# Final combine and output tail: outputs loaded back in quarters, residual preloaded into PSUM for the last two images, eviction shared by two engines

A Trainium2 kernel in raw Bass, reviewed for correctness before it was run.

## The reference

~~~python
import numpy as np
import jax
import jax.numpy as jnp
def _softmax(x, axis=-1):
    return jax.nn.softmax(x, axis=axis)
def _gelu(x):
    return jax.nn.gelu(x, approximate=True)
def _silu(x):
    return jax.nn.silu(x)
def _sigmoid(x):
    return jax.nn.sigmoid(x)
def _layernorm(x, axis=-1, eps=1e-05):
    m = jnp.mean(x, axis=axis, keepdims=True)
    v = jnp.var(x, axis=axis, keepdims=True)
    return (x - m) / jnp.sqrt(v + eps)
def _scatter_add(tgt, idx, src, axis=0):
    return tgt.at[idx].add(src)
def _segment_sum(src, seg, n):
    return jax.ops.segment_sum(src, seg, n)
kernel_name = 'mk_metaformer_d1_conv_nchw512_r4_4e329b'
def setup_inputs(seed: int=0):
    np.random.seed(seed)
    _w = jnp.asarray
    def _rec_inputs():
        import jax
        import jax.numpy as jnp
        _gk = jax.random.key(seed)
        x = -0.000125 + 0.9999 * jax.random.normal(jax.random.fold_in(_gk, 1), (4, 128, 32, 32), jnp.float32)
        return x
    x = _rec_inputs()
    def _L0_conv_setup():
        import jax, jax.numpy as jnp
        import numpy as np
        CH = 128
        CI = CH // 4
        DILS = (1, 4, 8, 12)
        GN_GROUPS = 32
        def conv2d(x, w, dil=1, pad=0):
            return jax.lax.conv_general_dilated(x, w, window_strides=(1, 1), padding=[(pad, pad), (pad, pad)], rhs_dilation=(dil, dil), dimension_numbers=('NCHW', 'OIHW', 'NCHW'))
        def group_norm(x, gamma, beta, groups=GN_GROUPS, eps=1e-05):
            N, C, H, W = x.shape
            xg = x.reshape(N, groups, C // groups, H, W)
            mu = jnp.mean(xg, axis=(2, 3, 4), keepdims=True)
            var = jnp.var(xg, axis=(2, 3, 4), keepdims=True)
            xn = ((xg - mu) * jax.lax.rsqrt(var + eps)).reshape(N, C, H, W)
            return xn * gamma[None, :, None, None] + beta[None, :, None, None]
        def dyn_branch(xd, w_cat, d):
            f = jax.nn.softmax(conv2d(xd, w_cat, dil=d, pad=d), axis=1)
            N, C, H, W = xd.shape
            xp = jnp.pad(xd, ((0, 0), (0, 0), (d, d), (d, d)))
            out = jnp.zeros_like(xd)
            k = 0
            for i in range(3):
                for j in range(3):
                    out = out + xp[:, :, i * d:i * d + H, j * d:j * d + W] * f[:, k:k + 1]
                    k += 1
            return out
        key = jax.random.key(seed)
        ks = jax.random.split(key, 16)
        s = 0.05
        return {'x': jax.random.normal(ks[0], (4, CH, 32, 32), jnp.float32), 'w_scale1': jax.random.normal(ks[1], (CI, CH, 1, 1), jnp.float32) * s, 'gn1_g': jnp.ones((CI,), jnp.float32), 'gn1_b': jnp.zeros((CI,), jnp.float32), 'w_cata': jax.random.normal(ks[2], (9, CI, 3, 3), jnp.float32) * s, 'w_catb': jax.random.normal(ks[3], (9, CI, 3, 3), jnp.float32) * s, 'w_catc': jax.random.normal(ks[4], (9, CI, 3, 3), jnp.float32) * s, 'w_catd': jax.random.normal(ks[5], (9, CI, 3, 3), jnp.float32) * s, 'w_scale2': jax.random.normal(ks[6], (CI, 5 * CI, 1, 1), jnp.float32) * s, 'gn2_g': jnp.ones((CI,), jnp.float32), 'gn2_b': jnp.zeros((CI,), jnp.float32), 'w_scale3': jax.random.normal(ks[7], (CH, CI, 1, 1), jnp.float32) * s, 'gn3_g': jnp.ones((CH,), jnp.float32), 'gn3_b': jnp.zeros((CH,), jnp.float32)}
    _L0_conv_all = _L0_conv_setup()
    _L0_conv_in = {k: v for k, v in _L0_conv_all.items() if k in ('w_scale1', 'gn1_g', 'gn1_b', 'w_cata', 'w_catb', 'w_catc', 'w_catd', 'w_scale2', 'gn2_g', 'gn2_b', 'w_scale3', 'gn3_g', 'gn3_b')}
    del _L0_conv_all
    def _L0_ffn_setup():
        import jax, jax.numpy as jnp
        import numpy as np
        B, S, D = (8, 512, 128)
        E, K, H = (8, 2, 512)
        key = jax.random.key(seed)
        ks = jax.random.split(key, 6)
        scale = 0.02
        return {'x': jax.random.normal(ks[0], (B, S, D), dtype=jnp.float32), 'gate_w': jax.random.normal(ks[1], (E, D), dtype=jnp.float32) * scale, 'w1': jax.random.normal(ks[2], (E, H, D), dtype=jnp.float32) * scale, 'b1': jax.random.normal(ks[3], (E, H), dtype=jnp.float32) * scale, 'w2': jax.random.normal(ks[4], (E, D, H), dtype=jnp.float32) * scale, 'b2': jax.random.normal(ks[5], (E, D), dtype=jnp.float32) * scale}
    _L0_ffn_all = _L0_ffn_setup()
    _L0_ffn_in = {k: v for k, v in _L0_ffn_all.items() if k in ('gate_w', 'w1', 'b1', 'w2', 'b2')}
    del _L0_ffn_all
    return {'x': x, 'L0_conv_w_scale1': _L0_conv_in['w_scale1'], 'L0_conv_gn1_g': _L0_conv_in['gn1_g'], 'L0_conv_gn1_b': _L0_conv_in['gn1_b'], 'L0_conv_w_cata': _L0_conv_in['w_cata'], 'L0_conv_w_catb': _L0_conv_in['w_catb'], 'L0_conv_w_catc': _L0_conv_in['w_catc'], 'L0_conv_w_catd': _L0_conv_in['w_catd'], 'L0_conv_w_scale2': _L0_conv_in['w_scale2'], 'L0_conv_gn2_g': _L0_conv_in['gn2_g'], 'L0_conv_gn2_b': _L0_conv_in['gn2_b'], 'L0_conv_w_scale3': _L0_conv_in['w_scale3'], 'L0_conv_gn3_g': _L0_conv_in['gn3_g'], 'L0_conv_gn3_b': _L0_conv_in['gn3_b'], 'L0_ffn_gate_w': _L0_ffn_in['gate_w'], 'L0_ffn_w1': _L0_ffn_in['w1'], 'L0_ffn_b1': _L0_ffn_in['b1'], 'L0_ffn_w2': _L0_ffn_in['w2'], 'L0_ffn_b2': _L0_ffn_in['b2']}
def reference(x, L0_conv_w_scale1, L0_conv_gn1_g, L0_conv_gn1_b, L0_conv_w_cata, L0_conv_w_catb, L0_conv_w_catc, L0_conv_w_catd, L0_conv_w_scale2, L0_conv_gn2_g, L0_conv_gn2_b, L0_conv_w_scale3, L0_conv_gn3_g, L0_conv_gn3_b, L0_ffn_gate_w, L0_ffn_w1, L0_ffn_b1, L0_ffn_w2, L0_ffn_b2):
    import jax
    import jax.numpy as jnp
    def _L0_conv_ref(x, w_scale1, gn1_g, gn1_b, w_cata, w_catb, w_catc, w_catd, w_scale2, gn2_g, gn2_b, w_scale3, gn3_g, gn3_b):
        import jax, jax.numpy as jnp
        import numpy as np
        CH = 128
        CI = CH // 4
        DILS = (1, 4, 8, 12)
        GN_GROUPS = 32
        def conv2d(x, w, dil=1, pad=0):
            return jax.lax.conv_general_dilated(x, w, window_strides=(1, 1), padding=[(pad, pad), (pad, pad)], rhs_dilation=(dil, dil), dimension_numbers=('NCHW', 'OIHW', 'NCHW'))
        def group_norm(x, gamma, beta, groups=GN_GROUPS, eps=1e-05):
            N, C, H, W = x.shape
            xg = x.reshape(N, groups, C // groups, H, W)
            mu = jnp.mean(xg, axis=(2, 3, 4), keepdims=True)
            var = jnp.var(xg, axis=(2, 3, 4), keepdims=True)
            xn = ((xg - mu) * jax.lax.rsqrt(var + eps)).reshape(N, C, H, W)
            return xn * gamma[None, :, None, None] + beta[None, :, None, None]
        def dyn_branch(xd, w_cat, d):
            f = jax.nn.softmax(conv2d(xd, w_cat, dil=d, pad=d), axis=1)
            N, C, H, W = xd.shape
            xp = jnp.pad(xd, ((0, 0), (0, 0), (d, d), (d, d)))
            out = jnp.zeros_like(xd)
            k = 0
            for i in range(3):
                for j in range(3):
                    out = out + xp[:, :, i * d:i * d + H, j * d:j * d + W] * f[:, k:k + 1]
                    k += 1
            return out
        xd = jax.nn.relu(group_norm(conv2d(x, w_scale1), gn1_g, gn1_b))
        outs = [dyn_branch(xd, w, d) for w, d in zip((w_cata, w_catb, w_catc, w_catd), DILS)]
        cat = jnp.concatenate([xd] + outs, axis=1)
        y = jax.nn.relu(group_norm(conv2d(cat, w_scale2), gn2_g, gn2_b))
        y = jax.nn.relu(group_norm(conv2d(y, w_scale3), gn3_g, gn3_b))
        return y
    def _L0_ffn_ref(x, gate_w, w1, b1, w2, b2):
        import jax, jax.numpy as jnp
        import numpy as np
        B, S, D = (8, 512, 128)
        E, K, H = (8, 2, 512)
        batch, seq, dim = x.shape
        x_flat = x.reshape(-1, dim)
        T = x_flat.shape[0]
        gate_logits = x_flat @ gate_w.T
        topk_vals, topk_idx = jax.lax.top_k(gate_logits, K)
        topk_w = jax.nn.softmax(topk_vals, axis=-1)
        comb = jnp.zeros((T, E), dtype=x_flat.dtype)
        comb = comb.at[jnp.arange(T)[:, None], topk_idx].add(topk_w)
        out = jnp.zeros_like(x_flat)
        for e in range(E):
            h = jax.nn.gelu(x_flat @ w1[e].T + b1[e], approximate=False)
            y = h @ w2[e].T + b2[e]
            out = out + comb[:, e:e + 1] * y
        return out.reshape(batch, seq, dim)
    def _gn(v, G=32, eps=1e-05):
        B_, C_, H_, W_ = v.shape
        g = v.reshape(B_, G, C_ // G, H_, W_)
        m = jnp.mean(g, axis=(2, 3, 4), keepdims=True)
        s = jnp.var(g, axis=(2, 3, 4), keepdims=True)
        return ((g - m) / jnp.sqrt(s + eps)).reshape(v.shape)
    def _ln_c(v, eps=1e-06):
        m = jnp.mean(v, axis=1, keepdims=True)
        s = jnp.var(v, axis=1, keepdims=True)
        return (v - m) / jnp.sqrt(s + eps)
    def _ln_t(v, eps=1e-05):
        m = jnp.mean(v, axis=-1, keepdims=True)
        s = jnp.var(v, axis=-1, keepdims=True)
        return (v - m) / jnp.sqrt(s + eps)
    def _to_tokens(v):
        B_, C_, H_, W_ = v.shape
        return v.reshape(B_, C_, H_ * W_).transpose(0, 2, 1)
    def _from_tokens(t, like):
        B_, C_, H_, W_ = like.shape
        return t.transpose(0, 2, 1).reshape(B_, C_, H_, W_)
    x = x + _L0_conv_ref(_ln_c(x), L0_conv_w_scale1, L0_conv_gn1_g, L0_conv_gn1_b, L0_conv_w_cata, L0_conv_w_catb, L0_conv_w_catc, L0_conv_w_catd, L0_conv_w_scale2, L0_conv_gn2_g, L0_conv_gn2_b, L0_conv_w_scale3, L0_conv_gn3_g, L0_conv_gn3_b)
    t = _to_tokens(x)
    t = t + _L0_ffn_ref(_ln_t(t), L0_ffn_gate_w, L0_ffn_w1, L0_ffn_b1, L0_ffn_w2, L0_ffn_b2)
    x = _from_tokens(t, x)
    return x
_drawn_inputs = setup_inputs
def setup_inputs(seed=0):
    import zlib
    import numpy as np
    out = dict(_drawn_inputs(seed))
    spreads = {'L0_conv_gn1_g': (1.0, 0.2),
     'L0_conv_gn1_b': (0.0, 0.1),
     'L0_conv_gn2_g': (1.0, 0.2),
     'L0_conv_gn2_b': (0.0, 0.1),
     'L0_conv_gn3_g': (1.0, 0.2),
     'L0_conv_gn3_b': (0.0, 0.1)}
    factors = {'L0_ffn_b1': 8.0, 'L0_ffn_b2': 4.854}
    for name, (base, spread) in spreads.items():
        noise = np.random.default_rng([zlib.crc32(name.encode()), seed]).standard_normal(out[name].shape)
        drawn = base * np.exp(spread * noise) if base else spread * noise
        out[name] = jnp.asarray(drawn.astype(out[name].dtype))
    for name, factor in factors.items():
        out[name] = (out[name] * factor).astype(out[name].dtype)
    return out
~~~

## The kernel before

This version passed the check below.

Parts that the change does not touch are left out, as marked.

~~~python
from contextlib import ExitStack
import concourse.bass as bass
import numpy as np
from concourse import mybir
from concourse.alu_op_type import AluOpType as ALU
ACT = mybir.ActivationFunctionType
F32 = mybir.dt.float32
F16 = mybir.dt.float16
I32 = mybir.dt.int32
U32 = mybir.dt.uint32
AX_X = mybir.AxisListType.X
P = 128
B, C, HH, WW = 4, 128, 32, 32
HW = HH * WW
T = B * HW
CI = 32
KK = 9
DILS = (1, 4, 8, 12)
ND = len(DILS)
PAD = max(DILS)
WP = HH + 2 * PAD
HALF = HW // 2
RH = HH // 2
PT = HW // P
TT = T // P
E, HID = 8, 512
HC = HID // P
NQ = 2 * TT
STEP = 2 * P
NJ = (2 * T + E * (STEP - 1)) // STEP
HT = TT // 2
KA = -(-(T - E * (STEP - 1)) // STEP)
QA = KA * STEP // P
LN_C_EPS, GN_EPS, LN_T_EPS = 1e-6, 1e-5, 1e-5
SX = 2.0 ** 7
SW = 2.0 ** 8
SF = 2.0 ** 12
COLS = {}
# ... lines 39 to 46 left out
NS = _cols()
WX = {"w1": (0, HID), "w2": (HID, 2 * HID), "b1": (2 * HID, 2 * HID + HC), "b2": (2 * HID + HC, 2 * HID + HC + 1)}
NWX = WX["b2"][1]
# ... lines 50 to 81 left out
def build(nc, x, small, c16, experts, out):
    ctx = ExitStack()
    with ctx:
        def sb(name, shape, dt=F32):
            return ctx.enter_context(nc.sbuf_tensor(name, shape, dt))
        def sem(name):
            return ctx.enter_context(nc.semaphore(name))
        X = sb("X", [P, T])
        prm = sb("prm", [P, NS])
        k16 = sb("k16", [P, NC16], F16)
        SCR = sb("SCR", [P, 2 * TT * C + STEP])
        RG = sb("RG", [P, P + E])
        WC1 = sb("WC1", [P, CI])
        WCS = sb("WCS", [P, 2, KK * ND * KK], F16)
        WCB = sb("WCB", [P, KK, ND, P // 2], F16)
        W2B = sb("W2B", [P, 5, P])
        MV = sb("MV", [P, 4, HW])
        MSQ, VAR, LOG = MV[:, 0, :], MV[:, 1, :], MV[:, 2:4, :]
        Z = sb("Z", [P, HW])
        RX = sb("RX", [P, 2 * WP * WP])
        XD = RX[:, 0:WP * WP].rearrange("p (h w) -> p h w", w=WP)
        XP = [RX[:, (2 + i) * WP * WP // 2:(3 + i) * WP * WP // 2].bitcast(F16).rearrange("p (h w) -> p h w", w=WP)
              for i in range(2)]
        HI = [slice(0, P // 2), slice(P // 2, P)]
        LO = HI[::-1]
        XTL = RX[:, 0:TT * (C + E)].rearrange("p (t n) -> p t n", t=TT)
        st = sb("st", [P, 2, 6])
        aff = sb("aff", [P, 16])
        FE = sb("FE", [P, 2, PT * B * KK])
        mx = sb("mx", [P, ND, PT * B])
        FHL = sb("FHL", [P, ND, PT * B * KK, 2], F16)
        FT = sb("FT", [P, ND, HW], F16)
        PRF = sb("PRF", [P, 8 * HW + STEP])
        PR = PRF[:, 0:8 * HW].rearrange("p (a n) -> p a n", a=8)
        DIRECT = MV[:, 0:2, :]
        SUM1, SUM2, RING, OWN = PR[:, 0:2, :], PR[:, 2:4, :], PR[:, 4:7, :], PR[:, 7, :]
        R3 = PR[:, 0:4, :]
        NROW = C
        XN = SCR[:, TT * C:TT * C + TT * NROW].rearrange("p (t n) -> p t n", n=NROW)
        XSQ = PR[:, 0:T // HW, :].rearrange("p a n -> p (a n)")
# ... lines 122 to 124 left out
        TOKEN_BANK = (5, 2, 3)
        OHN, RUN = 16, 4
        NRUN = OHN // RUN
        OHR = sb("OHR", [P, 2 * TT * P], F16)[:, :].rearrange("p (m i r n) -> p m i r n", i=NRUN, r=P, n=RUN)
        QB = NQ - QA
        ohq_at = KA * STEP
        ohq_to = ohq_at + 3 * TT * QB
        OHQ_B = PRF[:, ohq_at:ohq_to].bitcast(F16).rearrange("p (m v i q n) -> p m v i q n", v=3, i=NRUN, q=QB, n=RUN)
        OHQ_A = PRF[:, ohq_to:ohq_to + 3 * TT // 2 * QA].bitcast(F16).rearrange(
            "p (m v i q n) -> p m v i q n", v=3, i=NRUN, q=QA, n=RUN)
        WIDE = RX[:, TT * (C + E):2 * WP * WP].bitcast(F16)
        IOTA_R = WIDE[:, 0:P * RUN].rearrange("p (r n) -> p r n", n=RUN)
        YIN = SCR[:, 0:2 * TT * C].rearrange("p (t j c) -> p t j c", j=2, c=C)
        CMB = PR[:, 0:2, :].rearrange("p s (i n) -> p s i n", n=C)
        OUT = PR[:, 2:4, :]
# ... lines 140 to 153 left out
        NL = NJ - KA
# ... lines 155 to 161 left out
        NR = 8
        NWE = 4
        GX = RX[:, 0:NR * C].rearrange("p (r n) -> p r n", r=NR)
        YS = RX[:, NR * C:2 * NR * C].rearrange("p (r n) -> p r n", r=NR)
        WE = sb("WE", [P, NWE, NWX])
        XTA, YTA = SCR, PRF
        GF = MV[:, 2:4, :]
        GY = MV[:, 0, :].rearrange("p (s n) -> p s n", n=C)
        PS = ctx.enter_context(nc.psum_tensor("PS", [P, 8, 512], F32))
        xr = nc.dram_tensor("token_rows", [T, NROW], F32).ap()
        xra = nc.dram_tensor("first_token_rows", [T // 2, NROW], F32).ap()
        yr = nc.dram_tensor("expert_rows", [2 * T, C], F32).ap()
        def prm_(name):
            a, b = COLS[name]
            return prm[:, a:b]
        def k16_(name):
            a, b = C16[name]
            return k16[:, a:b]
        def bank(i, n=512):
            return PS[:, i, 0:n]
        def banks2(i):
# ... lines 183 to 220 left out
        gsub_done, gexp_done = sem("gsub_done"), sem("gexp_done")
        mask_done, rank_done = sem("mask_done"), sem("rank_done")
        scatter_ready = sem("scatter_ready")
        zeros_done, si_done = sem("zeros_done"), sem("si_done")
        qr_done, ohr_done, ohq_done = sem("qr_done"), sem("ohr_done"), sem("ohq_done")
        dest_done, steps_done, pad_done = sem("dest_done"), sem("steps_done"), sem("pad_done")
        first_steps_done = sem("first_steps_done")
        gather_ready = sem("gather_ready")
        g_in = [sem(f"g_in{j}") for j in range(8)]
        y_out = [sem(f"y_out{j}") for j in range(8)]
        xt_done, xtc_done, h_done, gelu_done = sem("xt_done"), sem("xtc_done"), sem("h_done"), sem("gelu_done")
        y_done, yt_done, to_done, ys_done = sem("y_done"), sem("yt_done"), sem("to_done"), sem("ys_done")
        y_in = [sem(f"y_in{i}") for i in range(2 * B)]
        comb_done, ot_done, fin_done = sem("comb_done"), sem("ot_done"), sem("fin_done")
        gates_done, gated_done = sem("gates_done"), sem("gated_done")
        comb4_done = sem("comb4_done")
        dve_step, pool_step = sem("dve_step"), sem("pool_step")
        out_done = [sem(f"out_done{b}") for b in range(B)]
        pool_held = sem("pool_held")
        PLAN = ('SsDssEsss', 'SsDssEsss', 'SsDssEsss', 'SPsPsDsPE')
        NPR = ND * KK
        def of_kind(kinds, n):
            return sum(1 for m in range(n) if PLAN[m // KK][m % KK] in kinds)
        FB_BANK = (2, 3, 4)
        LOWER_FILTERS_BANK = 4
        ROWS_OF = ((0, RH + DILS[0]), (RH + DILS[0], HH))
# ... lines 247 to 250 left out
        TOP = 3
        SOFTMAX_STEPS = (0, 1, 2, 3, 4, 6)
        FILTERS_AT = 2 * TOP + 8
        LOGITS_AT = (8, 9, 9, 10, 11, 12, 12, 13, 14)
        FIRST_FILTERS_AFTER = 5
        ACCUMULATE = []
# ... lines 257 to 268 left out
        NPAIR = NQ // 2
        OLAG = 1
        FIRST_OUT = 4
        FIRST_SCATTERS = 2
        ONES_AT = {1: (0,), 2: (1, 2, 3)}
        ONE_HOTS_AT = {2: (0,), 3: (1, 2, 3)}
# ... lines 275 to 283 left out
        LAST_WRITE = [min(m for m in range(NJ + 1) if complete(m) >= STEP * (k + 1)) for k in range(NPAIR)]
        def turned_out_by(j):
            begun = (j + 8) // 2 if j < NPAIR - 3 else (NPAIR + 4) // 2 + 3 * (j - NPAIR + 4) // 2
            return min(begun, sum(1 for m in LAST_WRITE if m <= j - OLAG))
        def turned_by(j):
            if j < 0:
                return 1
            return min(NPAIR, j + 3) if j > KA - 3 else min(KA, j + 3)
        def part(j, name):
            a, b = WX[name]
            return WE[:, j % NWE, a:b]
        def first_layer(j, c):
            at = (c % 2) * STEP
            return PS[:, 2 + 2 * (j % 2) + c // 2, at:at + STEP]
        IN, OUT_T = PS[:, 0, 0:STEP], PS[:, 1, 0:STEP]
        def second_layer(j):
            return PS[:, 6 if j < KA else 6 + j % 2, 0:STEP]
        def column(engine, j):
            return nc.values_load(ati[0:1, 1, j:j + 1], engines=(engine,), min_val=0, max_val=2 * T - 1,
                                  skip_runtime_bounds_check_because="a step begins at a slot of its expert")
        def load_outputs(engine, b, h):
            t0 = b * PT + h * PT // 2
            engine.dma_start(YIN[:, t0:t0 + PT // 2, :, :].rearrange("p t c n -> p (t c n)"),
                             yr.rearrange("(p t) n -> p (t n)", t=2 * TT)[:, 2 * t0 * C:2 * (t0 + PT // 2) * C]
                             ).then_inc(y_in[2 * b + h], 16)
        block = ctx.enter_context(nc.Block())
        @block.sync
        def _(sp):
            sp.dma_start(prm[:, :], small).then_inc(small_in, 16)
            for b in (1, 3):
                sp.dma_start(X[:, b * HW:(b + 1) * HW], x[b]).then_inc(x_in[b], 16)
            def store_rows(b):
                sp.wait_ge(xn_done, PT * (b + 1))
                if b < B // 2:
                    sp.dma_start(xra.rearrange("(p t) n -> p t n", t=HT)[:, b * PT:(b + 1) * PT, :],
                                 XN[:, b * PT:(b + 1) * PT, :]).then_inc(first_rows_out[b], 16)
                sp.dma_start(xr.rearrange("(p t) n -> p t n", t=TT)[:, b * PT:(b + 1) * PT, :],
                             XN[:, b * PT:(b + 1) * PT, :]).then_inc(rows_out[b], 16)
            def take_expert(j):
                if j == KA:
                    sp.wait_ge(steps_done, 2)
                if j >= NWE:
                    sp.wait_ge(yt_done, j - NWE + 1)
                e = nc.values_load(ati[0:1, 0, j:j + 1], engines=(mybir.EngineType.SP,), min_val=0, max_val=E - 1,
                                   skip_runtime_bounds_check_because="a count of experts passed, or an expert's number")
                sp.dma_start(WE[:, j % NWE, :], experts[:, bass.ds(e, 1), :].rearrange("p e n -> p (e n)")
                             ).then_inc(w_in[j % NWE], 16)
            for b in range(B // 2):
                store_rows(b)
            sp.wait_ge(first_steps_done, 1)
            for j in range(NWE):
                take_expert(j)
            for b in range(B // 2, B):
                store_rows(b)
            for j in range(NWE, NJ):
                take_expert(j)
            for j in range(NR):
                sp.wait_ge(y_out[j], 16 * ((NQ - 1 - j) // NR + 1))
            for b in range(B):
                load_outputs(sp, b, 0)
            for b in range(B):
                for h in range(2):
                    sp.wait_ge(fin_done, 2 * b + h + 1)
                    sp.dma_start(out[b][:, h * HALF:(h + 1) * HALF],
                                 OUT[:, b % 2, h * HALF:(h + 1) * HALF]).then_inc(out_done[b], 16)
            for b in range(B):
                sp.wait_ge(out_done[b], 32)
        @block.gpsimd
        def _(pool):
            for t in (XD, XP[0], XP[1], WCB, W2B):
                ap = t[:, :, :] if len(t.shape) == 3 else t[:, :, :, :].rearrange("p a b c -> p a (b c)")
                nc.gpsimd.memset(ap, 0.0).then_inc(zero_done, 1)
            for d in range(ND):
                for n in range(d * KK, (d + 1) * KK):
                    if PLAN[d][n % KK] == "s":
                        pool.wait_ge(prod_done, 2 * n + 2)
                        if of_kind("s", n) > of_kind("s", d * KK):
                            pool.wait_ge(ring_used, of_kind("s", n))
                        nc.gpsimd.tensor_tensor(SUM2[:, d % 2, :], SUM2[:, d % 2, :], product_buffer(n),
                                                ALU.add).then_inc(ring_used, 1)
            steps = [0]
            def chain(ins):
                steps[0] += 1
                ins.then_inc(pool_step, 1)
                pool.wait_ge(pool_step, steps[0])
            def token_variance(b):
                s = slice(b * PT, (b + 1) * PT)
                me, ve, mo, vo = (st4[:, s, k] for k in (1, 2, 4, 5))
                pool.wait_ge(tstat_done, b + 1)
                chain(nc.gpsimd.tensor_tensor(ts[:, 0, s], me, mo, ALU.subtract))
                chain(nc.gpsimd.tensor_tensor(ts[:, 0, s], ts[:, 0, s], ts[:, 0, s], ALU.mult))
# ... lines 375 to 380 left out
                chain(nc.gpsimd.tensor_scalar(ts[:, 2, s], ts[:, 2, s], -0.5, None, ALU.mult))
                pool.wait_ge(tstd_done, b + 1)
                nc.gpsimd.tensor_tensor(nb[:, s], ts[:, 2, s], rN[:, s], ALU.mult).then_inc(taff_done, 1)
            pool.wait_ge(logit_done, ND)
            nc.gpsimd.tensor_copy(IOTA_R, k16_("iota").unsqueeze(2).to_broadcast([P, P, RUN])).then_inc(wide_done, 1)
            for b in range(B // 2):
                token_variance(b)
                s = slice((b + 2) * HW, (b + 3) * HW)
                pool.wait_ge(r3_done, 2 * (b + 3))
                nc.gpsimd.tensor_tensor(X[:, s], X[:, s], R3[:, b + 2, :], ALU.add).then_inc(x1_done[b + 2], 2)
            for b in range(B // 2):
                pool.wait_ge(first_rows_out[b], 16)
            def gather(q):
                if q >= NR and q % 2 == 0:
                    pool.wait_ge(xt_done, (q - NR) // 2 + 1)
                    pool.sem_inc(pool_held, 1)
                nc.gpsimd.indirect_dma_start(GX[:, q % NR, :], None, xra if q < QA else xr, bass.IndirectOffsetOnAxis(
                    ap=dsti[:, 0, q:q + 1].bitcast(U32), axis=0)).then_inc(g_in[q % NR], 16)
            def scatter(q):
                if q % 2 == 0:
                    pool.wait_ge(ys_done, q // 2 + 1)
                    pool.sem_inc(pool_held, 1)
                nc.gpsimd.indirect_dma_start(yr, bass.IndirectOffsetOnAxis(ap=dsti[:, 1, q:q + 1].bitcast(U32), axis=0),
                                             YS[:, q % NR, :], None).then_inc(y_out[q % NR], 16)
            pool.wait_ge(gather_ready, 1)
            pool.sem_inc(pool_held, 1)
            for q in range(QA):
                gather(q)
            for q in range(2 * FIRST_SCATTERS):
                scatter(q)
            for b in range(B):
                pool.wait_ge(rows_out[b], 16)
            pool.wait_ge(gather_ready, 2)
            pool.sem_inc(pool_held, 1)
            for q in range(QA, NQ):
                gather(q)
                if (q - QA) % 2 == 1:
                    scatter(2 * FIRST_SCATTERS + (q - QA) // 2)
            for q in range(2 * FIRST_SCATTERS + (NQ - QA) // 2, NQ):
                scatter(q)
            pool.wait_ge(gates_done, 2)
            for b in range(B):
                if b >= 2:
                    pool.wait_ge(ot_done, 2 * (b - 1))
                for h in range(2):
                    t, i = b * PT + (h + 1) * PT // 2 - 1, (h + 1) * PT // 2 - 1
                    pool.wait_ge(y_in[2 * b + h], 16)
                    chain(nc.gpsimd.tensor_scalar(CMB[:, b % 2, i, :], YIN[:, t, 1, :], gates[:, 1, t:t + 1], None, ALU.mult))
                    pool.wait_ge(gated_done, 2 * b + h + 1)
                    nc.gpsimd.tensor_tensor(CMB[:, b % 2, i, :], CMB[:, b % 2, i, :], GY[:, i, :], ALU.add).then_inc(comb4_done, 1)
        @block.scalar
        def _(act):
            steps = [0]
            def inverse_std(out_, var, done):
                steps[0] += 1
                nc.scalar.activation(out_, var, ACT.Ln).then_inc(ln_done, 1)
                act.wait_ge(ln_done, steps[0])
                nc.scalar.activation(out_, out_, ACT.Exp, scale=-0.5).then_inc(done, 1)
            nc.scalar.preload_act_table_set("natural_log_exp_and_others")
            for b in (0, 2):
                act.dma_start(X[:, b * HW:(b + 1) * HW], x[b]).then_inc(x_in[b], 16)
            act.dma_start(k16[:, :], c16).then_inc(c16_in, 16)
            for b in range(B):
                act.wait_ge(x_in[b], 16)
                nc.scalar.activation(XSQ[:, b * HW:(b + 1) * HW], X[:, b * HW:(b + 1) * HW],
                                     ACT.Square).then_inc(xsq_done, 1)
            for h in range(2):
                act.wait_ge(mean_done, h + 1)
                nc.scalar.activation(MSQ[:, h * HALF:(h + 1) * HALF], bank(h), ACT.Square).then_inc(mean2_done, 1)
            for h in range(2):
                act.wait_ge(var_done, h + 1)
                inverse_std(MSQ[:, h * HALF:(h + 1) * HALF], VAR[:, h * HALF:(h + 1) * HALF], std_done)
            act.wait_ge(gvar_done, 1)
            inverse_std(aff[:, 3:4], aff[:, 1:2], gstd_done)
            act.wait_ge(gaff_done, 1)
            act.wait_ge(zero_done, 3)
            r = HI[1]
            for a, b in ROWS_OF:
                inner = (slice(PAD + a, PAD + b), slice(PAD, PAD + WW))
                nc.scalar.activation(XD[(slice(None),) + inner], plane(Z[:, :])[:, a:b, :], ACT.Relu,
                                     bias=aff[:, 5:6], scale=aff[:, 4:5]).then_inc(xd_done, 1)
                nc.scalar.activation(XP[1][(r,) + inner], plane(Z[r, :])[:, a:b, :], ACT.Relu,
                                     bias=aff[r, 7:8], scale=aff[r, 6:7]).then_inc(xh_done, 1)
            def evacuate_logits(d):
                if d >= 2:
                    act.wait_ge(tlog_done, d - 1)
                for h in range(2):
                    if d == 0 and h == 0:
                        act.wait_ge(upper_logit_done, 1)
                    else:
                        act.wait_ge(logit_done, d + 1)
                    nc.scalar.activation(LOG[:, d % 2, h * HALF:(h + 1) * HALF], PS[:, h, :],
                                         ACT.Copy, scale=1.0 / (SX * SW)).then_inc(log_done, 1)
            def exponential(d):
                act.wait_ge(fsub_done, d + 1)
                nc.scalar.activation(FE[:, d % 2, :], FE[:, d % 2, :], ACT.Exp).then_inc(fexp_done, 1)
                act.wait_ge(fn_done, d + 1)
                nc.scalar.activation(FHL[:, d, :, 0], FE[:, d % 2, :], ACT.Copy).then_inc(fhi_done, 1)
            def evacuate_filters(d):
                parts = [(ft_done, ftc_done, 5, slice(0, HW))]
# ... lines 481 to 483 left out
                for turned_, copied, b, s in parts:
                    act.wait_ge(turned_, d + 1)
                    nc.scalar.activation(FT[0:8 * KK, d, s], PS[0:8 * KK, b, :].bitcast(F16)[:, s], ACT.Copy).then_inc(copied, 1)
            for d in range(ND):
                evacuate_logits(d)
# ... lines 489 to 513 left out
            def evacuate_tokens(b, groups=range(PT // 2)):
                for g in (b * PT // 2 + i for i in groups):
                    act.wait_ge(tok_done, g + 1)
                    nc.scalar.activation(XTL[:, 2 * g:2 * g + 2, :].rearrange("p a n -> p (a n)"),
                                         PS[:, TOKEN_BANK[g % 3], 0:2 * (C + E)], ACT.Copy).then_inc(tokc_done, 1)
            def token_scale(b):
                act.wait_ge(tvar_done, b + 1)
# ... lines 521 to 526 left out
            def rows_of_ones(ready, buffer, m):
                act.wait_ge(oh_done, ready)
                nc.scalar.activation(buffer[:, m, 1, :, :, :], buffer[:, m, 2, :, :, :], ACT.Copy,
                                     scale=prm_("row")).then_inc(ohp_done, 1)
            relu3(0, 2)
            relu3(1, 2)
# ... lines 533 to 546 left out
            def turned(k):
                act.wait_ge(xt_done, k + 1)
                nc.scalar.activation(XTA[:, k * STEP:(k + 1) * STEP], IN, ACT.Copy).then_inc(xtc_done, 1)
            def gelu(j):
                act.wait_ge(w_in[j % NWE], 16 * (j // NWE + 1))
# ... lines 552 to 556 left out
            def finish(j):
                act.wait_ge(y_done, j + 1)
                nc.scalar.activation(YTA[:, j * STEP:(j + 1) * STEP], second_layer(j), ACT.Identity,
                                     bias=part(j, "b2")).then_inc(yt_done, 1)
            def turned_out(k):
                act.wait_ge(to_done, k + 1)
                nc.scalar.activation(YS[:, 2 * k:2 * k + 2, :].rearrange("p r n -> p (r n)"), OUT_T,
                                     ACT.Copy).then_inc(ys_done, 1)
            for b in range(B // 2):
                act.wait_ge(rows_out[b], 16)
# ... lines 567 to 585 left out
            act.wait_ge(gscale_done, 2)
            nc.scalar.activation(gw[:, 4, :], gw[:, 4, :], ACT.Ln).then_inc(gexp_done, 1)
            act.wait_ge(gexp_done, 2)
            nc.scalar.activation(gates[:, 0, :], gw[:, 4, :], ACT.Exp, scale=-1.0).then_inc(gates_done, 1)
            act.wait_ge(gates_done, 2)
            for j in range(NR):
                act.wait_ge(y_out[j], 16 * ((NQ - 1 - j) // NR + 1))
            for b in range(B):
                load_outputs(act, b, 1)
            for b in range(B):
                for h in range(2):
                    n = 2 * b + h
                    act.wait_ge(y_in[n], 16)
                    if n >= 2:
                        act.wait_ge(comb_done, n - 1)
                        act.wait_ge(comb4_done, n - 1)
                    for i in range(PT // 2):
                        t = b * PT + h * PT // 2 + i
                        last = nc.scalar.activation(GY[:, (n % 2) * PT // 2 + i, :], YIN[:, t, 0, :], ACT.Copy,
                                                    scale=gates[:, 0, t:t + 1])
                    last.then_inc(gated_done, 1)
        @block.vector
        def _(dve):
            steps = [0]
            def chain(ins):
                steps[0] += 1
                ins.then_inc(dve_step, 1)
                dve.wait_ge(dve_step, steps[0])
            nc.vector.memset(XTA[:, 2 * T:2 * T + STEP], 0.0).then_inc(pad_done, 1)
            dve.wait_ge(small_in, 16)
            a, g = COLS["w1"][0], COLS["gate"][0]
            nc.vector.tensor_copy(RG[:, 0:P], prm_("ident"))
            dve.wait_ge(wmean_done, 1)
            nc.vector.tensor_tensor(WC1[:, :], prm_("w1"), bank(7, CI), ALU.subtract).then_inc(wc_ready, 1)
            nc.vector.tensor_tensor(RG[:, P:P + E], prm_("gate"), PS[:, 7, CI:CI + E], ALU.subtract).then_inc(wc_ready, 1)
            chain(nc.vector.tensor_scalar(WCS[:, 0, :], prm_("wcat"), SW, None, ALU.mult))
            chain(nc.vector.scalar_tensor_tensor(WCS[:, 1, :], prm_("wcat"), SW, WCS[:, 0, :], ALU.mult, ALU.subtract))
            dve.wait_ge(zero_done, 5)
            for b in range(B):
                rows = slice(b * CI, (b + 1) * CI)
                for s in range(2):
                    o = 2 * KK * s + KK * (b % 2)
                    nc.vector.tensor_copy(WCB[rows, :, :, o:o + KK], WCS[rows, s, :].rearrange(
                        "p (t d k) -> p t d k", t=KK, d=ND)).then_inc(wcb_ready, 1)
                w2 = prm_("w2").rearrange("p (s o) -> p s o", s=5)
                nc.vector.tensor_copy(W2B[rows, 0, b * CI:(b + 1) * CI], w2[rows, 0, :]).then_inc(w2b_ready, 1)
                nc.vector.tensor_scalar(W2B[rows, 1:5, b * CI:(b + 1) * CI], w2[rows, 1:5, :], 1.0 / SF, None,
# ... lines 633 to 687 left out
            for n in range(NPR):
# ... lines 689 to 699 left out
                for h in range(2):
# ... lines 701 to 703 left out
                    nc.vector.tensor_tensor(plane(buffer[:, h * HALF:(h + 1) * HALF]),
                                            tap_view(XD, DILS[d], k, h * RH, RH),
                                            plane(bank(FB_BANK[(2 * n + h) % 3])), ALU.mult).then_inc(prod_done, 1)
                if kind == "E":
                    dve.wait_ge(prod_done, 2 * n + 2)
# ... lines 709 to 740 left out
            for b in range(2):
                for h in range(2):
                    s = slice(b * HW + h * HALF, b * HW + (h + 1) * HALF)
                    dve.wait_ge(r3_done, 2 * b + h + 1)
                    nc.vector.tensor_tensor(X[:, s], X[:, s], R3[:, b, h * HALF:(h + 1) * HALF], ALU.add).then_inc(x1_done[b], 1)
            def token_stats(b):
                for i in range(PT):
# ... lines 748 to 946 left out
            for k in range(turned_out_by(NJ + OLAG - 1), NPAIR):
                turned_out(k)
            dve.wait_ge(gexp_done, 1)
            nc.vector.tensor_scalar(gw[:, 4, :], gw[:, 3, :], 1.0, None, ALU.add).then_inc(gscale_done, 1)
            dve.wait_ge(gates_done, 1)
            nc.vector.tensor_tensor(gates[:, 1, :], gw[:, 3, :], gates[:, 0, :], ALU.mult).then_inc(gates_done, 1)
            dve.wait_ge(gates_done, 2)
            for b in range(B + 1):
                if b < B:
                    if b >= 2:
                        dve.wait_ge(ot_done, 2 * (b - 1))
                    for h in range(2):
                        dve.wait_ge(y_in[2 * b + h], 16)
                        dve.wait_ge(gated_done, 2 * b + h + 1)
                        for i in range(PT // 2 - 1):
                            t = b * PT + h * PT // 2 + i
                            last = nc.vector.scalar_tensor_tensor(CMB[:, b % 2, h * PT // 2 + i, :], YIN[:, t, 1, :],
                                                                  gates[:, 1, t:t + 1], GY[:, h * PT // 2 + i, :],
                                                                  ALU.mult, ALU.add)
                        last.then_inc(comb_done, 1)
                if b >= 1:
                    c = b - 1
                    if c >= 2:
                        dve.wait_ge(out_done[c - 2], 32)
                    for h in range(2):
                        dve.wait_ge(ot_done, 2 * c + h + 1)
                        nc.vector.tensor_tensor(OUT[:, c % 2, h * HALF:(h + 1) * HALF], bank(2 * (c % 2) + h),
                                                X[:, c * HW + h * HALF:c * HW + (h + 1) * HALF], ALU.add).then_inc(fin_done, 1)
        @block.tensor
        def _(pe):
            pe.wait_ge(small_in, 16)
            nc.tensor.matmul(bank(7, CI + E), prm_("avg"), prm[:, COLS["w1"][0]:COLS["gate"][1]],
                             start=True, stop=True).then_inc(wmean_done, 1)
            def per_image(first_bank, lhs, rhs, done, wait=None):
                for h in range(2):
                    for b in range(B):
                        if wait:
                            wait(b)
                        last = nc.tensor.matmul(PS[b * CI:(b + 1) * CI, first_bank + h, :], lhs,
                                                rhs[:, b * HW + h * HALF:b * HW + (h + 1) * HALF], start=True, stop=True)
                    last.then_inc(done, 1)
            per_image(0, prm_("avg")[:, 0:CI], X, mean_done, lambda b: pe.wait_ge(x_in[b], 16))
            per_image(4, prm_("avg")[:, 0:CI], XSQ, msq_done, lambda b: pe.wait_ge(xsq_done, b + 1))
            pe.wait_ge(wc_ready, 1)
            per_image(2, WC1[:, :], X, u_done)
            def keep_busy(n, b):
                for _ in range(n):
                    nc.tensor.matmul(bank(b), k16_("ident"), k16_("sel")[:, 0:HALF], start=True, stop=True)
            def logits(d, tap):
                if tap == 0 and d >= 1:
# ... lines 997 to 1023 left out
            def spread(g):
                n, h = g // 2, g % 2
                d, k = n // KK, n % KK
                if k == 0 and d == 0:
                    pe.wait_ge(ftc_done if h else upper_ftc_done, 1)
                elif k == 0 and h == 0:
                    pe.wait_ge(ftc_done, d + 1)
                if g >= 3:
                    pe.wait_ge(prod_done, g - 2)
                nc.tensor.matmul(bank(FB_BANK[g % 3]), k16_("sel")[0:8 * KK, k * P:(k + 1) * P],
                                 FT[0:8 * KK, d, h * HALF:(h + 1) * HALF], start=True, stop=True).then_inc(fb_done, 1)
            def accumulate(d, what, h):
                if what == "S":
# ... lines 1037 to 1044 left out
                nc.tensor.matmul(bank(6 + h), W2B[:, 1 + d, :], source[:, h * HALF:(h + 1) * HALF], start=False,
                                 stop=(d, what, h) == [a[1:] for a in ACCUMULATE if a[3] == h][-1]).then_inc(acc_done, 1)
            pe.wait_ge(c16_in, 16)
            keep_busy(30, 6)
            pe.wait_ge(wcb_ready, 2 * B)
            for h in range(2):
                for tap in range(KK):
                    for i, t in enumerate(XP):
                        if tap == 0:
                            pe.wait_ge(xl_done, 2 * h + i + 1)
                        last = nc.tensor.matmul(PS[i * (P // 2):(i + 1) * (P // 2), h, :], WCB[:, tap, 0, :],
                                                tap_view(t, DILS[0], tap, h * RH, RH), start=(tap == 0), stop=(tap == KK - 1))
                last.then_inc(logit_done if h else upper_logit_done, 1)
            for i in range(PT):
                turn_logits(0, i)
# ... lines 1060 to 1084 left out
            def third_conv(b, h, first):
                rows = slice(b * CI, (b + 1) * CI)
                nc.tensor.matmul(bank(first + h), prm_("w3")[rows, :], Y2[rows, h * HALF:(h + 1) * HALF],
                                 start=True, stop=True).then_inc(y3_done, 1)
            def tokens(b):
                for g in range(b * PT // 2, (b + 1) * PT // 2):
                    pe.wait_ge(x1_done[b], 1 if g % (PT // 2) < PT // 4 else 2)
                    if g == 1:
                        pe.wait_ge(r3_done, 4)
# ... lines 1094 to 1106 left out
            pe.wait_ge(last_stats_done, 2)
            nc.tensor.matmul(bank(4, 2 * B), prm_("group"), mv3[:, 0:2, :], start=True, stop=True).then_inc(gm_done, 1)
            keep_busy(12, 5)
            tokens(0)
# ... lines 1111 to 1117 left out
            nc.tensor.matmul(bank(1, E * HT), k16_("before"), half, start=True, stop=True)
            nc.tensor.matmul(PS[:, 1, E * HT:2 * E * HT], k16_("ones"), half, start=True, stop=True).then_inc(rank_done, 1)
            for b in range(2, B):
                tokens(b)
# ... lines 1122 to 1132 left out
            def ranks():
                pe.wait_ge(mask_done, 2)
                nc.tensor.matmul(bank(7, E * TT), k16_("before"), mask16[:, :], start=True, stop=True)
                nc.tensor.matmul(PS[:, 7, E * TT:2 * E * TT], k16_("ones"), mask16[:, :], start=True, stop=True).then_inc(rank_done, 1)
            def turn_in(k):
                if k >= 1:
# ... lines 1139 to 1155 left out
            def output(j):
# ... lines 1157 to 1159 left out
                if j >= 1:
                    pe.wait_ge(yt_done, j if j < KA else j - 1)
                for c in range(HC):
                    last = nc.tensor.matmul(second_layer(j), part(j, "w2")[:, c * C:(c + 1) * C],
# ... lines 1164 to 1176 left out
            for j in range(NJ + OLAG):
# ... lines 1178 to 1185 left out
                    turn_out(k)
                if j >= OLAG:
                    output(j - OLAG)
                for k in out[-1:]:
                    turn_out(k)
                for m in ONE_HOTS_AT.get(j, ()):
                    one_hot(2 + m + 1, OHQ_B, m, m, bank(7, 2 * QB), m == 0, m == 3)
                if j < NJ:
                    for k in range(turned_by(j - 1), turned_by(j)):
                        turn_in(k)
            for k in range(turned_out_by(NJ + OLAG - 1), NPAIR):
                turn_out(k)
            for b in range(B):
                if b >= 2:
                    pe.wait_ge(fin_done, 2 * (b - 1))
                for h in range(2):
                    pe.wait_ge(comb_done, 2 * b + h + 1)
                    for i in range(PT // 2):
                        if i == PT // 2 - 1:
                            pe.wait_ge(comb4_done, 2 * b + h + 1)
                        last = nc.tensor.transpose(PS[:, 2 * (b % 2) + h, i * P:(i + 1) * P],
                                                   CMB[:, b % 2, h * PT // 2 + i, :], prm_("ident"))
                    last.then_inc(ot_done, 1)
def kernel(**inputs):
    import concourse.bacc as _bacc
    from concourse.bass_utils import run_bass_kernel_spmd as _run
    a = {k.replace("L0_", ""): np.asarray(v) for k, v in inputs.items()}
    rep = lambda v: np.tile(v, (B, 1))
    col = lambda v, n: np.tile(v.reshape(-1, 1), (n, 1))
    wcat = np.stack([a[f"conv_w_cat{s}"].reshape(KK, CI, KK).transpose(1, 2, 0) for s in "abcd"], 2)
    c32, c16 = shape_constants()
    small = np.concatenate([
        col(a["conv_gn1_g"], B), col(a["conv_gn1_b"], B), col(a["conv_gn2_g"], B), col(a["conv_gn2_b"], B),
        col(a["conv_gn3_g"], 1), col(a["conv_gn3_b"], 1),
# ... lines 1220 to 1224 left out
    arrays = {
        "x": a["x"].reshape(B, C, HW), "small": small, "c16": c16,
        "experts": np.concatenate([
            a["ffn_w1"].transpose(2, 0, 1),
# ... lines 1229 to 1234 left out
    aps = {k: nc.dram_tensor(k, v.shape, mybir.dt.from_np(v.dtype), kind="ExternalInput").ap() for k, v in arrays.items()}
    out = nc.dram_tensor("out", [B, C, HW], F32, kind="ExternalOutput").ap()
# ... lines 1237 to 1240 left out
~~~

## The change

The change shortens the end of the kernel. Expert outputs return from DRAM in pieces of two token tiles, each with its own semaphore, so gating can start before a whole half image has landed. For images 2 and 3 the PE puts the residual `X` into idle banks 4 to 7 with an identity matmul, and the transposing matmuls accumulate onto it. Eviction then becomes a plain copy split between ScalarE and VectorE, and PE no longer waits for `fin_done`. The `k16` load is also issued later, behind the first two image loads.

~~~diff
--- before.py
+++ after.py
@@ -229,9 +229,10 @@
         g_in = [sem(f"g_in{j}") for j in range(8)]
         y_out = [sem(f"y_out{j}") for j in range(8)]
         xt_done, xtc_done, h_done, gelu_done = sem("xt_done"), sem("xtc_done"), sem("h_done"), sem("gelu_done")
         y_done, yt_done, to_done, ys_done = sem("y_done"), sem("yt_done"), sem("to_done"), sem("ys_done")
-        y_in = [sem(f"y_in{i}") for i in range(2 * B)]
+        y_in = [sem(f"y_in{i}") for i in range(4 * B)]
+        evicted_done = sem("evicted_done")
         comb_done, ot_done, fin_done = sem("comb_done"), sem("ot_done"), sem("fin_done")
         gates_done, gated_done = sem("gates_done"), sem("gated_done")
         comb4_done = sem("comb4_done")
         dve_step, pool_step = sem("dve_step"), sem("pool_step")
@@ -301,12 +302,13 @@
         def column(engine, j):
             return nc.values_load(ati[0:1, 1, j:j + 1], engines=(engine,), min_val=0, max_val=2 * T - 1,
                                   skip_runtime_bounds_check_because="a step begins at a slot of its expert")
         def load_outputs(engine, b, h):
-            t0 = b * PT + h * PT // 2
-            engine.dma_start(YIN[:, t0:t0 + PT // 2, :, :].rearrange("p t c n -> p (t c n)"),
-                             yr.rearrange("(p t) n -> p (t n)", t=2 * TT)[:, 2 * t0 * C:2 * (t0 + PT // 2) * C]
-                             ).then_inc(y_in[2 * b + h], 16)
+            for part in range(2):
+                t0 = b * PT + h * PT // 2 + part * PT // 4
+                engine.dma_start(YIN[:, t0:t0 + PT // 4, :, :].rearrange("p t c n -> p (t c n)"),
+                                 yr.rearrange("(p t) n -> p (t n)", t=2 * TT)[:, 2 * t0 * C:2 * (t0 + PT // 4) * C]
+                                 ).then_inc(y_in[4 * b + 2 * h + part], 16)
         block = ctx.enter_context(nc.Block())
         @block.sync
         def _(sp):
             sp.dma_start(prm[:, :], small).then_inc(small_in, 16)
@@ -342,9 +344,12 @@
             for b in range(B):
                 load_outputs(sp, b, 0)
             for b in range(B):
                 for h in range(2):
-                    sp.wait_ge(fin_done, 2 * b + h + 1)
+                    if b >= 2 and h == 0:
+                        sp.wait_ge(evicted_done, b - 1)
+                    else:
+                        sp.wait_ge(fin_done, 2 * b + h + 1 if b < 2 else b + 3)
                     sp.dma_start(out[b][:, h * HALF:(h + 1) * HALF],
                                  OUT[:, b % 2, h * HALF:(h + 1) * HALF]).then_inc(out_done[b], 16)
             for b in range(B):
                 sp.wait_ge(out_done[b], 32)
@@ -423,11 +428,11 @@
                 if b >= 2:
                     pool.wait_ge(ot_done, 2 * (b - 1))
                 for h in range(2):
                     t, i = b * PT + (h + 1) * PT // 2 - 1, (h + 1) * PT // 2 - 1
-                    pool.wait_ge(y_in[2 * b + h], 16)
+                    pool.wait_ge(y_in[4 * b + 2 * h + 1], 16)
                     chain(nc.gpsimd.tensor_scalar(CMB[:, b % 2, i, :], YIN[:, t, 1, :], gates[:, 1, t:t + 1], None, ALU.mult))
-                    pool.wait_ge(gated_done, 2 * b + h + 1)
+                    pool.wait_ge(gated_done, 4 * b + 2 * h + 2)
                     nc.gpsimd.tensor_tensor(CMB[:, b % 2, i, :], CMB[:, b % 2, i, :], GY[:, i, :], ALU.add).then_inc(comb4_done, 1)
         @block.scalar
         def _(act):
             steps = [0]
@@ -438,11 +443,12 @@
                 nc.scalar.activation(out_, out_, ACT.Exp, scale=-0.5).then_inc(done, 1)
             nc.scalar.preload_act_table_set("natural_log_exp_and_others")
             for b in (0, 2):
                 act.dma_start(X[:, b * HW:(b + 1) * HW], x[b]).then_inc(x_in[b], 16)
-            act.dma_start(k16[:, :], c16).then_inc(c16_in, 16)
             for b in range(B):
                 act.wait_ge(x_in[b], 16)
+                if b == 1:
+                    act.dma_start(k16[:, :], c16).then_inc(c16_in, 16)
                 nc.scalar.activation(XSQ[:, b * HW:(b + 1) * HW], X[:, b * HW:(b + 1) * HW],
                                      ACT.Square).then_inc(xsq_done, 1)
             for h in range(2):
                 act.wait_ge(mean_done, h + 1)
@@ -594,17 +600,23 @@
                 load_outputs(act, b, 1)
             for b in range(B):
                 for h in range(2):
                     n = 2 * b + h
-                    act.wait_ge(y_in[n], 16)
                     if n >= 2:
                         act.wait_ge(comb_done, n - 1)
                         act.wait_ge(comb4_done, n - 1)
                     for i in range(PT // 2):
                         t = b * PT + h * PT // 2 + i
+                        if i % 2 == 0:
+                            act.wait_ge(y_in[2 * n + i // 2], 16)
                         last = nc.scalar.activation(GY[:, (n % 2) * PT // 2 + i, :], YIN[:, t, 0, :], ACT.Copy,
                                                     scale=gates[:, 0, t:t + 1])
-                    last.then_inc(gated_done, 1)
+                        if i % 2 == 1:
+                            last.then_inc(gated_done, 1)
+            for b in range(2, B):
+                act.wait_ge(out_done[b - 2], 32)
+                act.wait_ge(ot_done, 2 * b + 1)
+                nc.scalar.activation(OUT[:, b % 2, 0:HALF], bank(4 + 2 * (b % 2)), ACT.Copy).then_inc(evicted_done, 1)
         @block.vector
         def _(dve):
             steps = [0]
             def chain(ins):
@@ -955,20 +967,24 @@
                 if b < B:
                     if b >= 2:
                         dve.wait_ge(ot_done, 2 * (b - 1))
                     for h in range(2):
-                        dve.wait_ge(y_in[2 * b + h], 16)
-                        dve.wait_ge(gated_done, 2 * b + h + 1)
                         for i in range(PT // 2 - 1):
                             t = b * PT + h * PT // 2 + i
+                            if i % 2 == 0:
+                                dve.wait_ge(y_in[4 * b + 2 * h + i // 2], 16)
+                                dve.wait_ge(gated_done, 4 * b + 2 * h + i // 2 + 1)
                             last = nc.vector.scalar_tensor_tensor(CMB[:, b % 2, h * PT // 2 + i, :], YIN[:, t, 1, :],
                                                                   gates[:, 1, t:t + 1], GY[:, h * PT // 2 + i, :],
                                                                   ALU.mult, ALU.add)
                         last.then_inc(comb_done, 1)
                 if b >= 1:
                     c = b - 1
                     if c >= 2:
                         dve.wait_ge(out_done[c - 2], 32)
+                        dve.wait_ge(ot_done, 2 * c + 2)
+                        nc.vector.tensor_copy(OUT[:, c % 2, HALF:HW], bank(5 + 2 * (c % 2))).then_inc(fin_done, 1)
+                        continue
                     for h in range(2):
                         dve.wait_ge(ot_done, 2 * c + h + 1)
                         nc.vector.tensor_tensor(OUT[:, c % 2, h * HALF:(h + 1) * HALF], bank(2 * (c % 2) + h),
                                                 X[:, c * HW + h * HALF:c * HW + (h + 1) * HALF], ALU.add).then_inc(fin_done, 1)
@@ -1194,18 +1210,24 @@
                     for k in range(turned_by(j - 1), turned_by(j)):
                         turn_in(k)
             for k in range(turned_out_by(NJ + OLAG - 1), NPAIR):
                 turn_out(k)
+            for b in range(2, B):
+                for h in range(2):
+                    nc.tensor.matmul(bank(4 + 2 * (b % 2) + h), prm_("ident"),
+                                     X[:, b * HW + h * HALF:b * HW + (h + 1) * HALF], start=True, stop=False)
             for b in range(B):
-                if b >= 2:
-                    pe.wait_ge(fin_done, 2 * (b - 1))
                 for h in range(2):
                     pe.wait_ge(comb_done, 2 * b + h + 1)
                     for i in range(PT // 2):
                         if i == PT // 2 - 1:
                             pe.wait_ge(comb4_done, 2 * b + h + 1)
-                        last = nc.tensor.transpose(PS[:, 2 * (b % 2) + h, i * P:(i + 1) * P],
-                                                   CMB[:, b % 2, h * PT // 2 + i, :], prm_("ident"))
+                        tile, cols = CMB[:, b % 2, h * PT // 2 + i, :], slice(i * P, (i + 1) * P)
+                        if b < 2:
+                            last = nc.tensor.transpose(PS[:, 2 * b + h, cols], tile, prm_("ident"))
+                        else:
+                            last = nc.tensor.matmul(PS[:, 4 + 2 * (b % 2) + h, cols], tile, prm_("ident"),
+                                                    start=False, stop=(i == PT // 2 - 1))
                     last.then_inc(ot_done, 1)
 def kernel(**inputs):
     import concourse.bacc as _bacc
     from concourse.bass_utils import run_bass_kernel_spmd as _run
~~~

## The check

The check is the build for the chip, then a run in the instruction-level simulator with its race detector on. The run must end, and the outputs must be finite and agree with the reference within bounds. The ways it can end:

A. it passes
B. a data race: two accesses to the same memory (SBUF, PSUM or DRAM) that nothing orders, a PSUM bank conflict among them
C. a semaphore race: a wait that different increments can meet, or an increment or clear that is not ordered with a wait and can change what the wait sees
D. deadlock or hang: instructions wait on each other for ever, whether the build finds the cycle, the simulator stops, or the run times out
E. NaN or inf turns up in an output or on the way
F. wrong values: finite, but they differ from the reference by more than the check allows
G. a read of memory that was never written or still holds another tile's data, or an access out of bounds
H. the build refuses the kernel: no space, an operand or instruction that the hardware rules do not allow, or a check of the builder such as low-precision accumulation
I. the chip stops the program with an error

## The review, before the run

**Banks 4 to 7 at the preload (highest risk).** `start=True, stop=False` on `bank(4 + 2 * (b % 2) + h)` has no wait of its own, so earlier readers must already be finished.
- NJ = 39 and KA = 9. Banks 4 and 5 last hold `first_layer(37)`. `output(38)` consumes the gelu results of step 38, and ScalarE runs gelu in order, so those reads are over.
- Banks 6 and 7 last hold `second_layer(38)` and `second_layer(37)`. `output(38)` itself waits only for `yt_done` >= 37.
- The closing `turn_out` calls must cover the other two finishes. The worst case, (5888 + 8·255)//256 = 30 late steps, makes `LAST_WRITE[31]` equal to 39. The last `turn_out` therefore has to see 39 `yt_done` increments before it reads `YTA`.
- The body of `turn_out` is not shown, but the earlier version would have been wrong without that wait. This is the place that deserves the least trust.

**PSUM accumulation.** The preload starts a group over all 512 columns of the bank, so every written bit is set. The four `start=False` matmuls then add to disjoint column ranges. Transposes in between touch only banks 0 to 3. The Trainium skill's PSUM page says a start clears bits only in its own 2 KiB bank, and that the stop flag has no effect on hardware. `stop` is set only on the last 128 columns, so a group check kept per element might object; one kept per bank would not.

**Operands.** `ident.T @ X` is X, and `tile.T @ ident` is the transpose, both fp32. N = 512 fp32 matmuls already exist in `per_image`. The identity products add no error that matters.

**X for images 2 and 3.** Pool writes it and increments `x1_done` by 2. PE waited for that in `tokens(b)`. Nothing shown writes X afterwards.

**Eviction.** `ot_done` counts 1 to 8.
- ScalarE waits for 5 and 7, then reads banks 4 and 6.
- VectorE waits for 6 and 8, then reads banks 5 and 7.
- No bank is read while PE still writes it, and no two engines share a bank.
- Images 0 and 1 keep banks 0 to 3, and `2 * b + h` agrees with the reader's `2 * (c % 2) + h`. Dropping PE's `fin_done` wait is safe because no output bank is reused.

**OUT reuse.** Both writers wait for `out_done[b - 2]` >= 32, which means both half stores have landed. SP waits for `evicted_done` 1 and 2 on the first halves. On second halves it waits for `fin_done` 5 and 6 (`b + 3`), and VectorE produces 2 + 2 + 1 + 1 = 6.

**y_in.** There are 16 semaphores, each raised once by 16. ScalarE's index `2 * n + i // 2` equals 4b + 2h + part. VectorE uses the same index at i = 0 and 2. Pool reads local tile 3 and waits on part 1. Slices are two tiles wide on both sides of the DMA. The loop variable `part` is local to `load_outputs` and does not disturb the helper `part(j, name)`.

**gated_done.** There are two increments per half, after tiles 1 and 3. VectorE's 4b + 2h + 1 and + 2, and Pool's + 2, match. `GY` reuse still waits for `comb_done` and `comb4_done` >= n - 1. `CMB` reuse still waits for `ot_done`.

**Deadlock.** ScalarE reaches its evictions after n = 7, which needs `comb_done` >= 6. VectorE produces that in its b = 2 trip, before it waits for `out_done[0]`. SP has stored images 0 and 1 before it waits on `evicted_done`. PE waits only on the combines. No cycle appears.

**k16 load.** It now follows the waits for `x_in[0]` and `x_in[1]`. Neither depends on PE, and PE keeps `pe.wait_ge(c16_in, 16)`. Pool's use of `k16` stays ordered through `logit_done`.

**Resources.** There are nine more semaphores and no new SBUF. The total appears under the 256 on the core, of which some are reserved.

Chances: A 0.87, B 0.04, C 0.01, D 0.02, E 0.005, F 0.02, G 0.01, H 0.02, I 0.005.

Forecast: A.

## The result

The version passed the check. It also gave the right result on a Trainium2 chip.

## An earlier try

An earlier version of this change failed with a semaphore race:

~~~text
SemaphoreRace: Activation (I-1723) waits for semaphore $247 out_done0 >= 16, which can be met by SP (I-431) (incremented it to 16) and also by SP (I-433) (incremented it to 32): on hardware the wait may pass after either.
~~~

From that version to this one:

~~~diff
--- before.py
+++ after.py
@@ -607,19 +607,19 @@
                     for i in range(PT // 2):
                         t = b * PT + h * PT // 2 + i
                         if i % 2 == 0:
                             act.wait_ge(y_in[2 * n + i // 2], 16)
                         last = nc.scalar.activation(GY[:, (n % 2) * PT // 2 + i, :], YIN[:, t, 0, :], ACT.Copy,
                                                     scale=gates[:, 0, t:t + 1])
                         if i % 2 == 1:
                             last.then_inc(gated_done, 1)
             for b in range(2, B):
-                act.wait_ge(out_done[b - 2], 16)
+                act.wait_ge(out_done[b - 2], 32)
                 act.wait_ge(ot_done, 2 * b + 1)
                 nc.scalar.activation(OUT[:, b % 2, 0:HALF], bank(4 + 2 * (b % 2)), ACT.Copy).then_inc(evicted_done, 1)
         @block.vector
         def _(dve):
             steps = [0]
             def chain(ins):
                 steps[0] += 1
                 ins.then_inc(dve_step, 1)
                 dve.wait_ge(dve_step, steps[0])
~~~

## Which parts matter

Each of these was run through the same check:

- the change without its part at lines 305 to 346 (from `t0 = b * PT + h * PT // 2`) of the kernel before: failed with a data race ("RaceCondition: Single-core race (core 0) / READ(SCR) without proper synchronization with prior op WRITE(SCR) that updates y_in0 to 16, but this READ only waited on y_in0 >= 0. The prior op is SDMA packets on HWDGE queue of SP (qSPDynamicHW) engines 0,1,2,3,4,5,6,7,8,9,10,11,12,13,14,15 (#48 on engine 0). / Prior Instruction I-422 :  SP DMACopy wait:S[y_out7]>=128 out=[dt.float32@SCR_set:[[8448, 128], [1, 1024]]] in=[dt.float32@expert_rows_set:[[8192, 128], [1, 1024]]] queue=qSPDynamicHW mode=Copy oob_is_err=True cce_op=AluOpType.bypass single_packet=Fals")
- the change without its part at lines 427 to 445 (from `pool.wait_ge(y_in[2 * b + h], 16)`) of the kernel before: failed with a data race ("RaceCondition: Single-core race (core 0) / READ(SCR) without proper synchronization with prior op WRITE(SCR) that updates y_in1 to 16, but this READ only waited on y_in1 >= 0. The prior op is SDMA packets on HWDGE queue of SP (qSPDynamicHW) engines 0,1,2,3,4,5,6,7,8,9,10,11,12,13,14,15 (#49 on engine 0). / Prior Instruction I-423 :  SP DMACopy out=[dt.float32@SCR_set+512:[[8448, 128], [1, 512]]] in=[dt.float32@expert_rows_set+512:[[8192, 128], [1, 512]]] queue=qSPDynamicHW mode=Copy oob_is_err=True cce_op=AluOpType.bypass single_packet=False ant_dge_prec")
- the change without its part at lines 598 to 606 (from `act.wait_ge(y_in[n], 16)`) of the kernel before: failed with a data race ("RaceCondition: Single-core race (core 0) / READ(SCR) without proper synchronization with prior op WRITE(SCR) that updates y_in1 to 16, but this READ only waited on y_in1 >= 0. The prior op is SDMA packets on HWDGE queue of SP (qSPDynamicHW) engines 0,1,2,3,4,5,6,7,8,9,10,11,12,13,14,15 (#49 on engine 0). / Prior Instruction I-423 :  SP DMACopy out=[dt.float32@SCR_set+512:[[8448, 128], [1, 512]]] in=[dt.float32@expert_rows_set+512:[[8192, 128], [1, 512]]] queue=qSPDynamicHW mode=Copy oob_is_err=True cce_op=AluOpType.bypass single_packet=False ant_dge_prec")

## Why

The simulator run settles the result: it ended, the race detector raised nothing, and the outputs agreed. Most places are held by a wait whose count can be written out.

**OUT reuse.** Images 2 and 3 write the `OUT` slots from which images 0 and 1 are stored. SP issues two stores per image, and both raise `out_done[b]` by 16. ScalarE now has `act.wait_ge(out_done[b - 2], 32)`, which only both stores together can meet. The earlier try waited for 16. The tool refused it because that value "can be met by SP (I-431) (incremented it to 16) and also by SP (I-433)". ScalarE overwrites only the first half, and a 16 could come from the other half's store. This one number separates the earlier try from the passing version.

**Quarter loads of YIN.** PT is 8, so each DMA covers 2 tiles, or 512 columns. Its semaphore index is 4b + 2h + part.
- ScalarE's `act.wait_ge(y_in[2 * n + i // 2], 16)` gives the same index.
- VectorE waits afresh at i = 0 and i = 2.
- Pool reads local tile 3 and waits on part 1.

Each left-out run put an old `y_in` index beside new ones and raced on SCR, the memory behind `YIN`:
- With the loads left whole, Pool's read of tile 3 would wait on `y_in[1]`, which another load raises. ScalarE and VectorE still wait on `y_in[0]` first. This fits the report "only waited on y_in0 >= 0".
- With Pool's old wait, tile 3 is guarded by `y_in[0]`, but it lands under `y_in[1]`. The report names `y_in1` and the write at SCR+512.
- With ScalarE's old wait, tiles 2 and 3 are read after `y_in[0]` alone. The report is the same.

By the code, the first and third of these would also hang. In the first, nothing raises `y_in[8]` and above, so the readers of image 2 stop there. In the third, `gated_done` rises once per half and stops at 3: VectorE waits for 4 while ScalarE waits for `comb_done` 2. The race was reported first, so those hangs are not run.

**Residual in PSUM.** The preload opens banks 4 to 7 with `start=True, stop=False`, and the matmuls with `start=False` add to it. A `start=True` on those later matmuls would clear the written bits of the bank. By the PSUM rule, data already there would not be added to where a later matmul overwrites it (not run).

**Eviction.** PE increments `ot_done` once per half. ScalarE waits for 5 and 7 and reads banks 4 and 6. VectorE waits for 6 and 8 and reads banks 5 and 7. SP's waits match: `evicted_done` 1 and 2, and `fin_done` 5 and 6 out of 2 + 2 + 1 + 1.

**Reuse of banks 4 to 7 from the expert loop.** The preload has no wait of its own, so it relies on waits that PE made earlier. The last `turn_out` probably supplies the one for banks 6 and 7, but its body is left out. The pass shows that some ordering exists in this run, not which line gives it.

No run leaves out the preload, the VectorE eviction or the `gated_done` waits in VectorE alone, so for these the pass is the only evidence.

## On a chip

This version also gave the right result on a Trainium2 chip, so the pass and the chip agree for these inputs. One right run does not show that every timing is safe: the Trainium skill's PSUM page describes colliding readers that get wrong data near the edge of the overlap window without any error, so the unseen ordering before the preload into banks 4 to 7 still rests on left-out code.

## The review in hindsight

The forecast was right. The steps that decided it were the counts. The review mapped `2 * n + i // 2` onto 4b + 2h + part and gave Pool tile 3 with part 1. The left-out runs broke index matches of this kind. It also read `out_done[b - 2]` >= 32 as "both half stores have landed", which is the line that the earlier try had wrong.

Two doubts it raised were closed by the run and not by its reading. It feared that a per-element group check might object to `stop` on the last 128 columns only, and the check did not. It inferred a `yt_done` wait in `turn_out` from the earlier version's correctness. That was sound reasoning about lines left out, and it said so; the run shows that some ordering exists, not that this wait gives it. No real flaw appears in what it could check.

## What to carry to other kernels

When one DMA is split into several with their own semaphores, recompute the index in every reader on every engine. Each left-out run above kept one side's old index and raced. When two stores in flight together raise one semaphore, a wait below their full sum can be met before both have landed, so wait for the sum before overwriting the source, or give each store its own semaphore. When PSUM is preloaded and then added to, check that only the preload carries the start flag for that bank.
